# Expert 0's hand-over from the sorted tokens to the first hidden matmul: two-half normalise, transpose and copy, a one-step slot-scale sum, and the semaphore counts and Vector order that go with them

A Trainium2 kernel in raw Bass, reviewed for correctness before it was run.

## The reference

~~~python
import numpy as np
import jax
import jax.numpy as jnp
def _softmax(x, axis=-1):
    return jax.nn.softmax(x, axis=axis)
def _gelu(x):
    return jax.nn.gelu(x, approximate=True)
def _silu(x):
    return jax.nn.silu(x)
def _sigmoid(x):
    return jax.nn.sigmoid(x)
def _layernorm(x, axis=-1, eps=1e-05):
    m = jnp.mean(x, axis=axis, keepdims=True)
    v = jnp.var(x, axis=axis, keepdims=True)
    return (x - m) / jnp.sqrt(v + eps)
def _scatter_add(tgt, idx, src, axis=0):
    return tgt.at[idx].add(src)
def _segment_sum(src, seg, n):
    return jax.ops.segment_sum(src, seg, n)
kernel_name = 'mk_flamingo_gated_d1_seqx_r8_606bfb'
def setup_inputs(seed: int=0):
    np.random.seed(seed)
    _w = jnp.asarray
    def _rec_inputs():
        import jax
        import jax.numpy as jnp
        _rk = jax.random.key(seed)
        x = -0.000125 + 0.9999 * jax.random.normal(jax.random.fold_in(_rk, 1), (4, 256, 256), jnp.float32)
        _lenS = 256 - jax.random.randint(jax.random.fold_in(_rk, 7), (4,), 0, max(1, 256 // 4) + 1, jnp.int32)
        _lenS2 = 256 - jax.random.randint(jax.random.fold_in(_rk, 8), (4,), 0, max(1, 256 // 4) + 1, jnp.int32)
        fside_BxS2xS2_0 = -3.05549e-07 + 0.0199987 * jax.random.normal(jax.random.fold_in(_rk, 11), (4, 256, 256), jnp.float32)
        _ctx_1024P = jax.random.normal(jax.random.fold_in(_rk, 12), (4, 16, 128), jnp.float32)
        _ctx_1024c = jax.random.dirichlet(jax.random.fold_in(_rk, 512), 0.3 * jnp.ones((16,), jnp.float32), (4, 256))
        _ctx_1024t = jnp.einsum('bsk,bkd->bsd', _ctx_1024c, _ctx_1024P)
        _ctx_1024t = _ctx_1024t * jax.lax.rsqrt(jnp.mean(jnp.square(_ctx_1024t)) + 1e-12) * 0.953939
        ctx_1024 = 6.82029e-06 + 0.0200006 * (_ctx_1024t + 0.3 * jax.random.normal(jax.random.fold_in(_rk, 612), (4, 256, 128), jnp.float32))
        _g = jax.random.normal(jax.random.fold_in(_rk, 9001), (2, 1), jnp.float32)
        _g = jnp.sign(_g) * jnp.maximum(jnp.abs(_g), 1.0) + (_g == 0) * 1.0
        g_xattn = _g[0]
        g_ffn = _g[1]
        return (x, fside_BxS2xS2_0, ctx_1024, g_xattn, g_ffn)
    x, fside_BxS2xS2_0, ctx_1024, g_xattn, g_ffn = _rec_inputs()
    def _L0_xattn_setup():
        import jax, jax.numpy as jnp
        import numpy as np
        EPS = 1e-06
        QMAX = 127.0
        def _smooth_quant_linear(x, w):
            amax_x = jnp.max(jnp.abs(x), axis=0)
            amax_w = jnp.max(jnp.abs(w), axis=0)
            s = jnp.sqrt(jnp.maximum(amax_x, EPS) / jnp.maximum(amax_w, EPS))
            s = jnp.maximum(s, EPS)
            xs = x / s
            ws = w * s
            x_scale = jnp.maximum(jnp.max(jnp.abs(xs), axis=-1, keepdims=True), EPS) / QMAX
            w_scale = jnp.maximum(jnp.max(jnp.abs(ws), axis=-1, keepdims=True), EPS) / QMAX
            x_q = jnp.clip(jnp.round(xs / x_scale), -QMAX, QMAX)
            w_q = jnp.clip(jnp.round(ws / w_scale), -QMAX, QMAX)
            return x_q @ w_q.T * x_scale * w_scale.T
        def _expert_forward(xe, guw, dw):
            h = _smooth_quant_linear(xe, guw)
            gate, up = jnp.split(h, 2, axis=-1)
            a = jax.nn.silu(gate) * up
            return _smooth_quant_linear(a, dw)
        key = jax.random.key(seed)
        k1, k2, k3 = jax.random.split(key, 3)
        E, T, D, I = (8, 256, 256, 128)
        x = jax.random.normal(k1, (E, T, D), dtype=jnp.float32)
        gate_up_weight = jax.random.normal(k2, (E, 2 * I, D), dtype=jnp.float32) * 0.02
        down_weight = jax.random.normal(k3, (E, D, I), dtype=jnp.float32) * 0.02
        return {'x': x, 'gate_up_weight': gate_up_weight, 'down_weight': down_weight}
    _L0_xattn_all = _L0_xattn_setup()
    _L0_xattn_in = {k: v for k, v in _L0_xattn_all.items() if k in ()}
    del _L0_xattn_all
    def _L0_ffn_setup():
        import jax, jax.numpy as jnp
        import numpy as np
        CAPACITY_FACTOR = 1.0
        def _top1_gate(x, w_gate):
            S, E = (x.shape[0], w_gate.shape[1])
            capacity = int(CAPACITY_FACTOR * S / E)
            logits = x @ w_gate
            gates = jax.nn.softmax(logits, axis=-1)
            idx1 = jnp.argmax(gates, axis=-1)
            mask1 = jax.nn.one_hot(idx1, E, dtype=gates.dtype)
            locations1 = jnp.cumsum(mask1, axis=0) - mask1
            mask1 = mask1 * (locations1 < capacity)
            locations1_s = jnp.sum(locations1 * mask1, axis=1).astype(jnp.int32)
            gates_masked = gates * mask1
            loc_oh = jax.nn.one_hot(locations1_s, capacity, dtype=gates.dtype) * jnp.sum(mask1, axis=1, keepdims=True)
            combine_weights = jnp.einsum('se,sc->sec', gates_masked, loc_oh)
            dispatch_mask = (combine_weights > 0).astype(gates.dtype)
            return (combine_weights, dispatch_mask)
        key = jax.random.key(seed)
        k1, k2, k3, k4 = jax.random.split(key, 4)
        B, T, D, E, F = (4, 256, 256, 8, 1024)
        hidden_states = jax.random.normal(k1, (B, T, D), dtype=jnp.float32)
        w_gate = jax.random.normal(k2, (D, E), dtype=jnp.float32) * 0.02
        w1 = jax.random.normal(k3, (E, D, F), dtype=jnp.float32) * 0.02
        w2 = jax.random.normal(k4, (E, F, D), dtype=jnp.float32) * 0.02
        return {'hidden_states': hidden_states, 'w_gate': w_gate, 'w1': w1, 'w2': w2}
    _L0_ffn_all = _L0_ffn_setup()
    _L0_ffn_in = {k: v for k, v in _L0_ffn_all.items() if k in ('w_gate', 'w1', 'w2')}
    del _L0_ffn_all
    return {'x': x, 'fside_BxS2xS2_0': fside_BxS2xS2_0, 'ctx_1024': ctx_1024, 'g_xattn': g_xattn, 'g_ffn': g_ffn, 'L0_ffn_w_gate': _L0_ffn_in['w_gate'], 'L0_ffn_w1': _L0_ffn_in['w1'], 'L0_ffn_w2': _L0_ffn_in['w2']}
def reference(x, fside_BxS2xS2_0, ctx_1024, g_xattn, g_ffn, L0_ffn_w_gate, L0_ffn_w1, L0_ffn_w2):
    import jax
    import jax.numpy as jnp
    def _L0_xattn_ref(x, gate_up_weight, down_weight):
        import jax, jax.numpy as jnp
        import numpy as np
        EPS = 1e-06
        QMAX = 127.0
        def _smooth_quant_linear(x, w):
            amax_x = jnp.max(jnp.abs(x), axis=0)
            amax_w = jnp.max(jnp.abs(w), axis=0)
            s = jnp.sqrt(jnp.maximum(amax_x, EPS) / jnp.maximum(amax_w, EPS))
            s = jnp.maximum(s, EPS)
            xs = x / s
            ws = w * s
            x_scale = jnp.maximum(jnp.max(jnp.abs(xs), axis=-1, keepdims=True), EPS) / QMAX
            w_scale = jnp.maximum(jnp.max(jnp.abs(ws), axis=-1, keepdims=True), EPS) / QMAX
            x_q = jnp.clip(jnp.round(xs / x_scale), -QMAX, QMAX)
            w_q = jnp.clip(jnp.round(ws / w_scale), -QMAX, QMAX)
            return x_q @ w_q.T * x_scale * w_scale.T
        def _expert_forward(xe, guw, dw):
            h = _smooth_quant_linear(xe, guw)
            gate, up = jnp.split(h, 2, axis=-1)
            a = jax.nn.silu(gate) * up
            return _smooth_quant_linear(a, dw)
        return jax.vmap(_expert_forward)(x, gate_up_weight, down_weight)
    def _L0_ffn_ref(hidden_states, w_gate, w1, w2):
        import jax, jax.numpy as jnp
        import numpy as np
        CAPACITY_FACTOR = 1.0
        def _top1_gate(x, w_gate):
            S, E = (x.shape[0], w_gate.shape[1])
            capacity = int(CAPACITY_FACTOR * S / E)
            logits = x @ w_gate
            gates = jax.nn.softmax(logits, axis=-1)
            idx1 = jnp.argmax(gates, axis=-1)
            mask1 = jax.nn.one_hot(idx1, E, dtype=gates.dtype)
            locations1 = jnp.cumsum(mask1, axis=0) - mask1
            mask1 = mask1 * (locations1 < capacity)
            locations1_s = jnp.sum(locations1 * mask1, axis=1).astype(jnp.int32)
            gates_masked = gates * mask1
            loc_oh = jax.nn.one_hot(locations1_s, capacity, dtype=gates.dtype) * jnp.sum(mask1, axis=1, keepdims=True)
            combine_weights = jnp.einsum('se,sc->sec', gates_masked, loc_oh)
            dispatch_mask = (combine_weights > 0).astype(gates.dtype)
            return (combine_weights, dispatch_mask)
        B, T, D = hidden_states.shape
        x = hidden_states.reshape(-1, D)
        combine_weights, dispatch_mask = _top1_gate(x, w_gate)
        dispatched = jnp.einsum('sec,sm->ecm', dispatch_mask, x)
        h = jax.nn.gelu(jnp.einsum('ecd,edf->ecf', dispatched, w1))
        expert_out = jnp.einsum('ecf,efd->ecd', h, w2)
        combined = jnp.einsum('sec,ecm->sm', combine_weights, expert_out)
        return combined.reshape(B, T, D)
    x = x + jnp.tanh(g_xattn[0]) * _L0_xattn_ref(_layernorm(x, axis=-1), fside_BxS2xS2_0, ctx_1024)
    x = x + jnp.tanh(g_ffn[0]) * _L0_ffn_ref(_layernorm(x, axis=-1), L0_ffn_w_gate, L0_ffn_w1, L0_ffn_w2)
    return x
_drawn_inputs = setup_inputs
def setup_inputs(seed=0):
    import zlib
    import numpy as np
    out = dict(_drawn_inputs(seed))
    spreads = {}
    factors = {'fside_BxS2xS2_0': 6.183,
     'ctx_1024': 6.156,
     'L0_ffn_w_gate': 3.058,
     'L0_ffn_w1': 2.917,
     'L0_ffn_w2': 2.85}
    for name, (base, spread) in spreads.items():
        noise = np.random.default_rng([zlib.crc32(name.encode()), seed]).standard_normal(out[name].shape)
        drawn = base * np.exp(spread * noise) if base else spread * noise
        out[name] = jnp.asarray(drawn.astype(out[name].dtype))
    for name, factor in factors.items():
        out[name] = (out[name] * factor).astype(out[name].dtype)
    return out
~~~

## The kernel before

This version passed the check below.

Parts that the change does not touch are left out, as marked.

~~~python
import concourse.bass as bass
from concourse import mybir
from contextlib import ExitStack
def gated_smoothquant_moe_kernel(nc, x_in, ctx_in, down_in, g_xattn, g_ffn, w_gate, w1, w2, out):
    F32 = mybir.dt.float32
    BF16 = mybir.dt.bfloat16
    F32R = mybir.dt.float32r
    I32 = mybir.dt.int32
    ALU = mybir.AluOpType
    ACT = mybir.ActivationFunctionType
    AX = mybir.AxisListType.X
    P = 128
    B, T, D = x_in.shape
    I = down_in.shape[2]
    E, _, F = w1.shape
    J = T // P
    K = D // P
    C = B * T // E
    NF = F // P
    G = E + 1
    assert (T, D, I, C) == (256, 256, P, P) and ctx_in.shape[1] == 2 * I
    EPS, LN_EPS, QMAX = 1e-6, 1e-5, 127.0
    ROUND = 12582912.0
    CHOSEN = 4096.0
    NOWHERE = float(1 << 20)
    NW1, NW2 = 5, 5
    ctx = ExitStack()
    with ctx:
        def sb(name, shape, dt=F32):
            return ctx.enter_context(nc.sbuf_tensor(name, shape, dt))
        def ps(name, shape, dt=F32):
            return ctx.enter_context(nc.psum_tensor(name, shape, dt))
        def sem(name):
            return ctx.enter_context(nc.semaphore(name))
# ... lines 35 to 120 left out
        sidx = sb("sidx", [P, E], I32)
        rsx = sb("rsx", [P, 2, E])
        lrel = sb("lrel", [P, B * J, E])
        half = sb("half", [P, B * J, E])
# ... lines 125 to 132 left out
        w2_sb = sb("w2_sb", [P, 3, NF * D])
        gr = sb("gr", [P, E, D])
        w2p = sb("w2p", [P, 2, NF, 2, D], F32R)
        xg = rows_w[:, :, 0]
        xgT = rows_w[:, :, 1].rearrange("p x (k c) -> p x k c", k=K)
        hh = sb("hh", [P, 2, NF, C], F32R)
        hl = sb("hl", [P, 2, NF, C], F32R)
        w1_place = [w1_sb[:, i] for i in range(3)] + [x[:].rearrange("p b j d -> p (b j d)"),
                                                      wide_a[:, 2:4].rearrange("p b c -> p (b c)")]
        w2_place = [w2_sb[:, i] for i in range(3)] + [cw[:].rearrange("p b j d -> p (b j d)"),
                                                      wide_b[:, 0:2].rearrange("p b c -> p (b c)")]
        assert len(w1_place) == NW1 and len(w2_place) == NW2
        yo = xrow[:, 0:2, 0:D]
        bk = [ps(f"bk{i}", [P, 2, 512]) for i in range(B)]
        XD = bk[0][:, 0, 0:D]
        IDX = bk[0][:, 1, 0:E]
        RS = bk[1][:, 0, 0:4 * E]
        GT = bk[3][:, 1, 0:2 * E]
        HB = [bk[0], bk[1]]
        YB = [bk[2][:, 0, :], bk[2][:, 1, :]]
        XT = bk[3][:, 0, 0:K * C]
        def places(b):
            return bk[b][:, 1, 64:64 + J * E].rearrange("p (j e) -> p j e", e=E)
        x_here = [sem(f"x_here{b}") for b in range(B)]
        cw_here = [sem(f"cw_here{b}") for b in range(B)]
        small_here = sem("small_here")
        wg_here = sem("wg_here")
        dw_here = sem("dw_here")
        w1_here = [sem(f"w1_here{i}") for i in range(NW1)]
        w2_here = [sem(f"w2_here{i}") for i in range(NW2)]
        plain_out = sem("plain_out")
        rows_here = [sem(f"rows_here{e}") for e in range(E)]
        out_scattered = [sem("out_scattered0"), sem("out_scattered1")]
        consts, pool_c, dve_c, dve_consts = sem("consts"), sem("pool_c"), sem("dve_c"), sem("dve_consts")
        tanh_ready = sem("tanh_ready")
        shift1_ready, shift2_ready = sem("shift1_ready"), sem("shift2_ready")
        mean_w_ready, wgc_ready = sem("mean_w_ready"), sem("wgc_ready")
        var1_ready, rstd1_ready, xn_ready = sem("var1_ready"), sem("rstd1_ready"), sem("xn_ready")
        xn3_ready = sem("xn3_ready")
        tw_ready, tx_ready, ratio1_ready = sem("tw_ready"), sem("tx_ready"), sem("ratio1_ready")
        scale1_ready, gate_w_ready = sem("scale1_ready"), sem("gate_w_ready")
        scaled1, t2_ready = [sem("scaled1x"), sem("scaled1w")], [sem("t2x_ready"), sem("t2w_ready")]
        recip1_ready = sem("recip1_ready")
        quant1, rounded1 = [sem("quant1x"), sem("quant1w")], [sem("rounded1x"), sem("rounded1w")]
        t3_ready, moved1, row1_ready, row1_moved = sem("t3_ready"), sem("moved1"), sem("row1_ready"), sem("row1_moved")
        h_ready, gate_ready, up_ready = sem("h_ready"), sem("gate_ready"), sem("up_ready")
        silu_ready, act_ready = sem("silu_ready"), sem("act_ready")
        dT_ready = sem("dT_ready")
        ratio2_ready, scale2_ready = sem("ratio2_ready"), sem("scale2_ready")
        scaled2, t4_ready, q2s_ready, recip2_ready = sem("scaled2"), sem("t4_ready"), sem("q2s_ready"), sem("recip2_ready")
        scales_out_ready = sem("scales_out_ready")
        quant2, rounded2, t5_ready, moved2 = sem("quant2"), sem("rounded2"), sem("t5_ready"), sem("moved2")
        o_ready, x1_ready, lg_ready = sem("o_ready"), sem("x1_ready"), sem("lg_ready")
        mean2_ready, square2_ready, relr_ready = sem("mean2_ready"), sem("square2_ready"), sem("relr_ready")
        onehot_ready, place_ready, hot0_ready = sem("onehot_ready"), sem("place_ready"), sem("hot0_ready")
        hotc_ready, tokens_ready, carried_ready = sem("hotc_ready"), sem("tokens_ready"), sem("carried_ready")
        sorted_ready, index_ready, slots_ready = sem("sorted_ready"), sem("index_ready"), sem("slots_ready")
        gidx_ready, sidx_ready = sem("gidx_ready"), sem("sidx_ready")
        lrel_ready, half_ready, chosen_ready, gates_ready = sem("lrel_ready"), sem("half_ready"), sem("chosen_ready"), sem("gates_ready")
        w2high_ready, w2low_ready = sem("w2high_ready"), sem("w2low_ready")
        hid_ready, gelu_ready = sem("hid_ready"), sem("gelu_ready")
        hhigh_ready, hlow_ready = sem("hhigh_ready"), sem("hlow_ready")
        xg_ready, xT_ready, xgT_ready = sem("xg_ready"), sem("xT_ready"), sem("xgT_ready")
        y_used, y_ready = sem("y_used"), sem("y_ready")
        block = ctx.enter_context(nc.Block())
        @block.sync
        def _(sp):
            def load_x(b):
                sp.dma_start(x[:, b], x_in[b].rearrange("(p j) d -> p j d", j=J)).then_inc(x_here[b], 16)
            def load_cw(b):
                sp.dma_start(cw[:, b], ctx_in[b].rearrange("(j p) d -> p j d", p=P)).then_inc(cw_here[b], 16)
            load_x(0)
            load_x(1)
            load_cw(0)
            load_x(2)
            load_cw(1)
            sp.dma_start(wg[:], w_gate.rearrange("(k p) e -> p k e", p=P)).then_inc(wg_here, 16)
            sp.dma_start(gates[:, 0:1], g_xattn.partition_broadcast(P)).then_inc(small_here, 16)
            sp.dma_start(gates[:, 1:2], g_ffn.partition_broadcast(P)).then_inc(small_here, 16)
            load_x(3)
            load_cw(2)
            load_cw(3)
            sp.dma_start(dw[:], down_in.rearrange("b (k p) i -> p b k i", p=P)).then_inc(dw_here, 16)
            def load_w1(e):
                if e >= 1:
# ... lines 218 to 237 left out
            sp.wait_ge(rows_here[3], 16)
            sp.wait_ge(xgT_ready, 1)
            load_w1(3)
            for e in range(4, E):
# ... lines 242 to 246 left out
        def _(pool):
            step = [0]
            done = {}
            def mark(ins):
                step[0] += 1
                ins.then_inc(pool_c, 1)
                return step[0]
            def link(ins):
                pool.wait_ge(pool_c, mark(ins))
            mark(nc.gpsimd.memset(ident[:], 0.0))
            mark(nc.gpsimd.memset(identb[:], 0.0))
            mark(nc.gpsimd.memset(upper[:], 1.0))
            mark(nc.gpsimd.memset(upper_eq[:], 1.0))
            link(nc.gpsimd.memset(upper_own[:], 1.0))
            nc.gpsimd.affine_select(out=ident[:], in_=ident[:], compare_op=ALU.not_equal, fill=1.0, base=0,
                                    pattern=[[-1, P]], channel_multiplier=1).then_inc(consts, 1)
            nc.gpsimd.affine_select(out=identb[:], in_=identb[:], compare_op=ALU.not_equal, fill=1.0, base=0,
# ... lines 264 to 305 left out
            def round1(b, a):
                pool.wait_ge(quant1[a], b + 1)
                nc.gpsimd.tensor_scalar(qb1[:, b, J * a:J * (a + 1)], qf1[:, b, J * a:J * (a + 1)], -ROUND, 1.0,
                                        ALU.add, ALU.mult).then_inc(rounded1[a], 1)
            def act_product(b):
                pool.wait_ge(silu_ready, b + 1)
# ... lines 312 to 323 left out
            def round2(b):
                pool.wait_ge(quant2, b + 1)
                for k in range(K):
                    nc.gpsimd.tensor_scalar(wd2[:, b, k], qf2[:, b, J + k], -ROUND, q2s[:, b, J + k:J + k + 1],
                                            ALU.add, ALU.mult)
                nc.gpsimd.tensor_scalar(qa2[:, b], qf2[:, b, 0:J], -ROUND, 1.0, ALU.add, ALU.mult).then_inc(rounded2, 1)
            def std1_all():
                pool.wait_ge(rstd1_ready, B)
                done["std1"] = mark(nc.gpsimd.tensor_tensor(std1[:], ve1[:], rs1[:], ALU.mult))
            def mean2(b):
                pool.wait_ge(lg_ready, b + 1)
                pool.wait_ge(pool_c, done["std1"])
                link(nc.gpsimd.tensor_tensor(nm2[:, b], lg[:, b, :, E], std1[:, b], ALU.mult))
                nc.gpsimd.tensor_tensor(nm2[:, b], nm2[:, b], nm1[:, b], ALU.add).then_inc(mean2_ready, 1)
            def rstd2(g):
                bs = slice(*((0, B - 1), (B - 1, B))[g])
# ... lines 340 to 415 left out
        def _(act):
            act.wait_ge(dve_consts, 1)
            nc.scalar.activation(unused[:], mhalf[:, 0, 0:1], ACT.Silu)
            def tanh_gates():
                act.wait_ge(small_here, 32)
                nc.scalar.activation(tg[:], gates[:], ACT.Tanh).then_inc(tanh_ready, 1)
            def norm1(b):
                act.wait_ge(shift1_ready, b + 1)
                for j in range(J):
                    last = nc.scalar.activation(xn[:, b, j], x[:, b, j], ACT.Identity, scale=rs1[:, b, j:j + 1],
                                                bias=sh1[:, b, j:j + 1])
                last.then_inc(xn_ready, 1)
            def scale1(b, a):
                act.wait_ge(scale1_ready, b + 1)
                for k in range(K):
                    c = a * K + k
# ... lines 432 to 434 left out
            def quantise1(b, a):
                act.wait_ge(recip1_ready, b + 1)
                for j in range(J):
                    c = a * J + j
# ... lines 439 to 441 left out
            def move_row1(b):
                act.wait_ge(row1_ready, b + 1)
                nc.scalar.activation(xrow[:, b], bk[b][:, 1, 0:T + J * G], ACT.Copy).then_inc(row1_moved, 1)
            def move1(b):
                act.wait_ge(t3_ready, b + 1)
                nc.scalar.activation(intsT[:, b].bitcast(F32), bk[b][:, 0, :], ACT.Copy).then_inc(moved1, 1)
            def silu(b):
                act.wait_ge(gate_ready, b + 1)
                nc.scalar.activation(sg[:, b], g_sb[:, b], ACT.Silu).then_inc(silu_ready, 1)
            def scale2(b):
                act.wait_ge(scale2_ready, b + 1)
                nc.scalar.activation(aw[:, b, 0], a_sb[:, b], ACT.Identity, scale=sc3[:, b, 0:1])
                nc.scalar.activation(aw[:, b, 1], bk[b][:, 1, 0:D], ACT.Identity,
                                     scale=sc3[:, b, 1:2]).then_inc(scaled2, 1)
            def quantise2(b):
                act.wait_ge(recip2_ready, b + 1)
                for c in range(2 * J):
                    last = nc.scalar.activation(qf2[:, b, c], bk[b][:, 0, c * I:(c + 1) * I], ACT.Identity,
                                                scale=q2r[:, b, c:c + 1], bias=ROUND)
                last.then_inc(quant2, 1)
            def move2(b):
                act.wait_ge(t5_ready, b + 1)
                nc.scalar.activation(aT2[:, b], bk[b][:, 0, 0:T // 2].bitcast(BF16), ACT.Copy)
                nc.scalar.activation(wT2[:, b], bk[b][:, 1, 0:D + G], ACT.Copy).then_inc(moved2, 1)
            def square2(b):
                act.wait_ge(x1_ready, b + 1)
                act.wait_ge(mean2_ready, b + 1)
                for j in range(J):
                    last = nc.scalar.activation(wide_a[:, b, j * D:(j + 1) * D], x1[:, b, j], ACT.Square,
                                                bias=nm2[:, b, j:j + 1], accum_out=ve2[:, b, j:j + 1])
                last.then_inc(square2_ready, 1)
            def split_high(e):
                act.wait_ge(w2_here[e % NW2], 16 * (e // NW2 + 1))
                if e >= 2:
                    act.wait_ge(y_used, e - 1)
                w2v = w2_place[e % NW2].rearrange("p (n d) -> p n d", n=NF)
                for n in (0, NF // 2):
# ... lines 479 to 522 left out
            move2(2)
            square2(0)
            move2(3)
            square2(1)
            square2(2)
            square2(3)
            split_high(0)
            act.wait_ge(lrel_ready, 1)
            nc.scalar.activation(half[:], lrel[:], ACT.Tanh, scale=0.5).then_inc(half_ready, 1)
            nc.scalar.activation(unused[:], mhalf[:, 0, 0:1], ACT.Gelu_apprx_tanh)
            split_high(1)
            def gelu(e, m):
                act.wait_ge(hid_ready, 2 * e + m + 1)
                nc.scalar.activation(HB[e % 2][:, m, :], HB[e % 2][:, m, :], ACT.Gelu_apprx_tanh).then_inc(gelu_ready, 1)
            def hidden_high(e, m):
                act.wait_ge(gelu_ready, 2 * e + m + 1)
                if e >= 2:
                    act.wait_ge(y_used, e - 1)
                nc.scalar.activation(hh[:, e % 2, 4 * m:4 * m + 4].rearrange("p n c -> p (n c)"), HB[e % 2][:, m, :],
                                     ACT.Copy).then_inc(hhigh_ready, 1)
            def turned(e):
                act.wait_ge(xT_ready, e + 1)
                if e >= B:
                    act.wait_ge(hid_ready, 2 * (e - B) + 2)
                nc.scalar.activation(xgT[:, e % B].rearrange("p k c -> p (k c)"), XT, ACT.Copy).then_inc(xgT_ready, 1)
            for e in range(E):
                if e >= 2:
                    split_high(e)
                gelu(e, 0)
                if e + 1 < E and e != 1:
                    turned(e + 1)
                hidden_high(e, 0)
                gelu(e, 1)
                hidden_high(e, 1)
                if e == 1:
                    turned(2)
        @block.vector
        def _(dve):
            chain = [0]
            done = {}
            def mark(ins):
                chain[0] += 1
                ins.then_inc(dve_c, 1)
                return chain[0]
            def link(ins):
                dve.wait_ge(dve_c, mark(ins))
            nc.vector.memset(powers[:, 0], -0.5)
# ... lines 570 to 584 left out
            def var(b):
                dve.wait_ge(dve_c, done["aggr", b])
                nc.vector.tensor_scalar(nm1[:, b], mv1[:, b, :, 0], -1.0, None, ALU.mult)
                nc.vector.tensor_scalar(ve1[:, b], mv1[:, b, :, 1], LN_EPS, None, ALU.add).then_inc(var1_ready, 1)
            def amax_w(b):
                dve.wait_ge(tw_ready, b + 1)
                nc.vector.tensor_reduce(am1[:, b, K:2 * K], bk[b][:, 1, :].rearrange("p (k t) -> p k t", k=K), AX,
                                        ALU.max, apply_absolute_value=True)
            def amax_x(b):
                dve.wait_ge(tx_ready, b + 1)
                done["amax1", b] = mark(nc.vector.tensor_reduce(
                    am1[:, b, 0:K], bk[b][:, 0, :].rearrange("p (k t) -> p k t", k=K), AX, ALU.max,
                    apply_absolute_value=True))
            def amax1(b):
                dve.wait_ge(tw_ready, b + 1)
                dve.wait_ge(tx_ready, b + 1)
                done["amax1", b] = mark(nc.vector.tensor_reduce(
                    am1[:, b], bk[b][:].rearrange("p a (k t) -> p (a k) t", k=K), AX, ALU.max,
                    apply_absolute_value=True))
            def guard1(b):
# ... lines 605 to 616 left out
            def amax2(b, a):
                dve.wait_ge(t2_ready[a], b + 1)
                done["amax2", b, a] = mark(nc.vector.tensor_reduce(
                    am2[:, b, a * J:(a + 1) * J], bk[b][:, a, :].rearrange("p (j d) -> p j d", j=J), AX, ALU.max,
                    apply_absolute_value=True))
            def guard2(b):
# ... lines 623 to 677 left out
            def lmax_(b):
                dve.wait_ge(lg_ready, b + 1)
                done["lmax", b] = mark(nc.vector.tensor_reduce(lmax[:, b], lg[:, b, :, 0:E], AX, ALU.max))
            def ge(b):
                dve.wait_ge(dve_c, done["lmax", b])
# ... lines 683 to 690 left out
            def pmax_(b):
                dve.wait_ge(dve_c, done["prio", b])
                done["pmax", b] = mark(nc.vector.tensor_reduce(pmax[:, b], prio[:, b], AX, ALU.max))
            def onehot_(b):
                dve.wait_ge(dve_c, done["pmax", b])
# ... lines 696 to 702 left out
            def loc_(b):
                dve.wait_ge(place_ready, b + 1)
                done["loc", b] = mark(nc.vector.tensor_reduce(loc[:, b], places(b), AX, ALU.min))
            def hotc_(b):
                dve.wait_ge(dve_c, done["loc", b])
# ... lines 708 to 735 left out
                    dve.wait_ge(shift2_ready, 2)
                    nc.vector.tensor_tensor(carried_last[:], hot.to_broadcast([P, n, 2, E]),
                                            rsd[:, B - 1].unsqueeze(3).to_broadcast([P, n, 2, E]),
                                            ALU.mult).then_inc(carried_ready, 1)
            lg_all = lg[:].rearrange("p b j g -> p (b j) g")[:, :, 0:E]
            n_all = [P, B * J, E]
            def lrel_a():
                dve.wait_ge(dve_c, done["lmax", B - 1])
                done["lrel"] = mark(nc.vector.tensor_tensor(
                    lrel[:], lg_all, lmax[:].rearrange("p b j -> p (b j)").unsqueeze(2).to_broadcast(n_all), ALU.subtract))
            def lrel_b():
                dve.wait_ge(dve_c, done["lrel"])
                dve.wait_ge(relr_ready, 1)
                nc.vector.tensor_tensor(lrel[:], lrel[:],
                                        relr[:].rearrange("p b j -> p (b j)").unsqueeze(2).to_broadcast(n_all),
                                        ALU.mult).then_inc(lrel_ready, 1)
            def gidx_():
                dve.wait_ge(index_ready, B)
                nc.vector.tensor_scalar(gidx[:], IDX, -1.0, 0.0, ALU.add, ALU.max).then_inc(gidx_ready, 1)
            def scales_in():
                dve.wait_ge(slots_ready, B)
                high = nc.vector.tensor_copy(rsx[:].rearrange("p a e -> p (a e)"), RS[:, 0:2 * E])
                link(high)
                done["scales_in"] = mark(nc.vector.tensor_tensor(rsx[:].rearrange("p a e -> p (a e)"),
                                                                 rsx[:].rearrange("p a e -> p (a e)"),
                                                                 RS[:, 2 * E:4 * E], ALU.add))
            def near_in():
                dve.wait_ge(sorted_ready, B)
                dve.wait_ge(dve_c, done["scales_in"])
                nc.vector.tensor_scalar(xg[:, 0], XD, rsx[:, 0, 0:1], rsx[:, 1, 0:1], ALU.mult,
                                        ALU.add).then_inc(xg_ready, 1)
            def sidx_():
                link(nc.vector.tensor_scalar(gone[:], IDX, 0.0, NOWHERE, ALU.is_equal, ALU.mult))
                nc.vector.scalar_tensor_tensor(out=sidx[:], in0=IDX, scalar=-1.0, in1=gone[:], op0=ALU.add,
                                               op1=ALU.add).then_inc(sidx_ready, 1)
            def near_turned():
                dve.wait_ge(xT_ready, 1)
                nc.vector.tensor_copy(xgT[:, 0].rearrange("p k c -> p (k c)"), XT).then_inc(xgT_ready, 1)
            bn(0)
            aggr(0)
            var(0)
            bn(1)
            aggr(1)
            var(1)
            bn(2)
            amax_w(0)
            aggr(2)
            var(2)
            amax_x(0)
            guard1(0)
            recip_w(0)
            centre_w()
            ratio1(0)
            amax1(1)
            guard1(1)
            bn(3)
            recip_w(1)
            ratio1(1)
            aggr(3)
# ... lines 795 to 889 left out
            pmax_(3)
            token(0)
            onehot_(3)
            hot0_(2)
            loc_(1)
            loc_(2)
            hotc_(1)
            hot0_(3)
            rs_high(0)
            hotc_(2)
            rs_low(0)
            loc_(3)
            ovr(0)
            token(1)
            hotc_(3)
            ovr(1)
            gidx_()
            lrel_a()
            lrel_b()
            scales_in()
            near_in()
            sidx_()
            near_turned()
            def expert_in(e):
                dve.wait_ge(rows_here[e], 16)
                if e >= B:
                    dve.wait_ge(xT_ready, e - B + 1)
                nc.vector.tensor_scalar(xg[:, e % B], gr[:, e], rsx[:, 0, e:e + 1], rsx[:, 1, e:e + 1], ALU.mult,
                                        ALU.add).then_inc(xg_ready, 1)
            def split_low(e):
                w2v = w2_place[e % NW2].rearrange("p (n d) -> p n d", n=NF)
                for h in range(2):
                    dve.wait_ge(w2high_ready, 2 * e + h + 1)
                    part = slice(h * NF // 2, (h + 1) * NF // 2)
                    last = nc.vector.tensor_tensor(w2p[:, e % 2, part, 1], w2v[:, part],
                                                   w2p[:, e % 2, part, 0].bitcast(F32), ALU.subtract)
                last.then_inc(w2low_ready, 1)
            def hidden_low(e, m):
                dve.wait_ge(hhigh_ready, 2 * e + m + 1)
                part = slice(4 * m, 4 * m + 4)
                nc.vector.tensor_tensor(hl[:, e % 2, part].rearrange("p n c -> p (n c)"), HB[e % 2][:, m, :],
                                        hh[:, e % 2, part].bitcast(F32).rearrange("p n c -> p (n c)"),
                                        ALU.subtract).then_inc(hlow_ready, 1)
            def expert_add(e):
                dve.wait_ge(y_used, e + 1)
                dve.wait_ge(rows_here[e], 16)
                if e >= 2:
                    dve.wait_ge(out_scattered[e % 2], 16 * (e // 2))
                link(nc.vector.scalar_tensor_tensor(out=yo[:, e % 2], in0=YB[e % 2][:, 0:D], scalar=gt[:, e:e + 1],
                                                    in1=gr[:, e], op0=ALU.mult, op1=ALU.add))
                nc.vector.scalar_tensor_tensor(out=yo[:, e % 2], in0=YB[e % 2][:, D:2 * D], scalar=gt[:, e:e + 1],
                                               in1=yo[:, e % 2], op0=ALU.mult, op1=ALU.add).then_inc(y_ready, 1)
            split_low(0)
            expert_in(1)
            dve.wait_ge(half_ready, 1)
            link(nc.vector.tensor_scalar(below[:], half[:], -1.0, 1.0, ALU.mult, ALU.add))
            link(nc.vector.reciprocal(below[:], below[:]))
            link(nc.vector.scalar_tensor_tensor(out=ex[:], in0=half[:], scalar=1.0, in1=below[:], op0=ALU.add, op1=ALU.mult))
            hidden_low(0, 0)
            link(nc.vector.tensor_reduce(zs[:], ex[:], AX, ALU.add))
            link(nc.vector.reciprocal(zs[:], zs[:]))
            link(nc.vector.tensor_copy(zparts[:, :, 0], zs[:]))
            link(nc.vector.tensor_tensor(zparts[:, :, 1], zs[:], zparts[:, :, 0].bitcast(F32), ALU.subtract))
            nc.vector.tensor_tensor(chosen[:],
                                    onehot[:].rearrange("p b j e -> p (b j) e").unsqueeze(2).to_broadcast([P, B * J, 2, E]),
# ... lines 955 to 962 left out
            dve.wait_ge(gates_ready, 1)
            link(nc.vector.tensor_scalar(glow[:], GT[:, E:2 * E], tg[:, 1:2], None, ALU.mult))
            link(nc.vector.scalar_tensor_tensor(out=gt[:], in0=GT[:, 0:E], scalar=tg[:, 1:2], in1=glow[:], op0=ALU.mult,
                                                op1=ALU.add))
            for e in range(2, E):
                expert_add(e - 2)
# ... lines 969 to 974 left out
            expert_add(E - 1)
        @block.tensor
        def _(pe):
            pe.wait_ge(consts, 3)
            def fill(b, a, n):
                for _ in range(n):
                    nc.tensor.matmul(bk[b][:, a, :], upper[:], identb[:].unsqueeze(1).to_broadcast([P, 4, P]),
                                     start=True, stop=True)
            def fill_up(b, n):
# ... lines 984 to 1048 left out
            def down_turn(b):
                pe.wait_ge(dw_here, 16)
                pe.wait_ge(row1_moved, b + 1)
                for k in range(K):
                    ins = nc.tensor.transpose(bk[b][:, 1, k * P:(k + 1) * P], dw[:, b, k], ident[:])
                ins.then_inc(dT_ready, 1)
            def turn4(b):
                pe.wait_ge(scaled2, b + 1)
                for a in range(2):
                    for j in range(J):
                        c = a * J + j
                        ins = nc.tensor.transpose(bk[b][:, 0, c * I:(c + 1) * I], aw[:, b, a, j * P:(j + 1) * P],
                                                  ident[:])
                ins.then_inc(t4_ready, 1)
            def turn5(b):
                pe.wait_ge(rounded2, b + 1)
                for k in range(K):
                    nc.tensor.transpose(bk[b][:, 1, k * P:(k + 1) * P], wd2[:, b, k], ident[:])
                for k in range(K):
                    nc.tensor.matmul(bk[b][:, 1, D:D + G], wd2[:, b, k], wgc[:, k], start=(k == 0), stop=(k == K - 1))
                t5 = bk[b][:, 0, :].bitcast(BF16)
                for j in range(J):
                    ins = nc.tensor.transpose(t5[:, j * P:(j + 1) * P], qa2[:, b, j], identb[:])
                ins.then_inc(t5_ready, 1)
            def product2(b):
                pe.wait_ge(moved2, b + 1)
                for j in range(J):
                    ins = nc.tensor.matmul(bk[b][:, j, 0:D + G], aT2[:, b, j * P:(j + 1) * P],
                                           wT2[:, b], start=True, stop=True)
                ins.then_inc(o_ready, 1)
            def positions(b):
# ... lines 1080 to 1084 left out
                for n, (bb, jj) in enumerate((bb, jj) for bb in range(b) for jj in range(J)):
                    nc.tensor.matmul(dst, ones[:], onehot[:, bb, jj].unsqueeze(1).to_broadcast([P, J, E]),
                                     start=(n == 0), stop=False)
                for j in range(J):
                    for jj in range(J):
                        tri = upper_own if jj == j else upper_eq if jj < j else upper
                        ins = nc.tensor.matmul(dst[:, j], tri[:], onehot[:, b, jj], start=(b == 0 and jj == 0),
                                               stop=(jj == J - 1 and (b == 0 or j == J - 1)))
                ins.then_inc(place_ready, 1)
            def sort(b):
                pe.wait_ge(hot0_ready, b + 1)
                pe.wait_ge(x1_ready, b + 1)
                for j in range(J):
                    ins = nc.tensor.matmul(XD, hot0[:, b, j], x1[:, b, j], start=(b == 0 and j == 0),
                                           stop=(b == B - 1 and j == J - 1))
                ins.then_inc(sorted_ready, 1)
            def index(b):
# ... lines 1102 to 1104 left out
                for j in range(J):
                    ins = nc.tensor.matmul(IDX, hotc[:, b, j], tokens[:, b, j], start=(b == 0 and j == 0),
                                           stop=(b == B - 1 and j == J - 1))
                ins.then_inc(index_ready, 1)
            def scales(b):
                pe.wait_ge(hotc_ready, b + 1)
                pe.wait_ge(carried_ready, 1 if b < B - 1 else 2)
                if b == 0:
                    pe.wait_ge(x1_ready, 2)
                    pe.wait_ge(lg_ready, 2)
                for j in range(J):
                    if b < B - 1:
                        ins = nc.tensor.matmul(RS, hotc[:, b, j], carried[:, b, j].rearrange("p a e -> p (a e)"),
                                               start=(b == 0 and j == 0), stop=False)
                    else:
                        ins = nc.tensor.matmul(RS[:, 0:2 * E], hotc[:, b, j].bitcast(F32),
                                               carried_last[:, j].rearrange("p a e -> p (a e)"), start=False,
                                               stop=(j == J - 1))
                ins.then_inc(slots_ready, 1)
            def slot_gates():
                pe.wait_ge(chosen_ready, 1)
                for n in range(B * J):
                    ins = nc.tensor.matmul(GT, hotc[:, n // J, n % J], chosen[:, n].rearrange("p a e -> p (a e)"), start=(n == 0), stop=(n == B * J - 1))
                ins.then_inc(gates_ready, 1)
            def slots_turn(e):
                pe.wait_ge(xg_ready, e + 1)
                if e >= 1:
                    pe.wait_ge(xgT_ready, e)
                xv = xg[:, e % B].rearrange("p (f k) -> p k f", k=K)
                for k in range(K):
                    ins = nc.tensor.transpose(XT[:, k * C:(k + 1) * C], xv[:, k], ident[:])
                ins.then_inc(xT_ready, 1)
            def hidden(e, m, n0=None, n1=None):
                n0, n1 = (4 * m, 4 * m + 4) if n0 is None else (n0, n1)
                if n0 == 0:
                    pe.wait_ge(xgT_ready, e + 1)
                    pe.wait_ge(w1_here[e % NW1], 16 * (e // NW1 + 1))
                if e >= 2:
                    pe.wait_ge(hlow_ready, 2 * (e - 2) + m + 1)
                wv = w1_place[e % NW1].rearrange("p (k f) -> p k f", k=K)
                for n in range(n0, n1):
                    for k in range(K):
                        ins = nc.tensor.matmul(HB[e % 2][:, m, (n % 4) * C:(n % 4 + 1) * C], wv[:, k, n * P:(n + 1) * P],
                                               xgT[:, e % B, k], start=(k == 0), stop=(k == K - 1))
                if n1 % 4 == 0:
                    ins.then_inc(hid_ready, 1)
            def expert_out(e):
# ... lines 1152 to 1154 left out
                for n in range(NF):
                    if n % 4 == 0:
                        pe.wait_ge(hlow_ready, 2 * e + n // 4 + 1)
                    nc.tensor.matmul(YB[e % 2], hh[:, e % 2, n], w2p[:, e % 2, n].rearrange("p a d -> p (a d)"),
                                     start=(n == 0), stop=False)
                    ins = nc.tensor.matmul(YB[e % 2][:, 0:D], hl[:, e % 2, n], w2p[:, e % 2, n, 0],
                                           start=False, stop=(n == NF - 1))
                ins.then_inc(y_used, 1)
# ... lines 1163 to 1213 left out
            product2(1)
            product2(2)
            turn5(3)
            positions(0)
            positions(1)
            product2(3)
            sort(0)
            sort(1)
            positions(2)
            index(0)
            positions(3)
            sort(2)
            index(1)
            sort(3)
            scales(0)
            index(2)
            scales(1)
            index(3)
            scales(2)
            scales(3)
            fill(2, 0, 3)
            slots_turn(0)
            fill(2, 0, 1)
            hidden(0, 0)
            hidden(0, 1, 4, 6)
            slots_turn(1)
            hidden(0, 1, 6, 8)
            for e in range(1, E):
                hidden(e, 0)
                if 1 < e < E - 1:
                    slots_turn(e + 1)
                hidden(e, 1)
                if e == 1:
                    slot_gates()
                    slots_turn(2)
                expert_out(e - 1)
            expert_out(E - 1)
_INS = ['x', 'ctx_gu', 'ctx_d', 'g_xattn', 'g_ffn', 'w_gate', 'w1', 'w2']
def kernel(x, fside_BxS2xS2_0, ctx_1024, g_xattn, g_ffn, L0_ffn_w_gate, L0_ffn_w1, L0_ffn_w2):
    import numpy as _np
    import concourse.bacc as _bacc
    from concourse import mybir as _mybir
    from concourse.bass_utils import run_bass_kernel_spmd as _run
# ... lines 1257 to 1259 left out
    for name, a in zip(_INS, given):
        a = _np.ascontiguousarray(a)
        arrays[f"in_{name}"] = a
        args.append(nc.dram_tensor(f"in_{name}", a.shape, _mybir.dt.from_np(a.dtype), kind="ExternalInput").ap())
    out = nc.dram_tensor("out_0", tuple(x.shape), _mybir.dt.float32, kind="ExternalOutput").ap()
# ... lines 1265 to 1268 left out
~~~

## The change

The change shortens the critical path into expert 0's first matmul. The normalise, the PE transpose and the copy to `xgT[:, 0]` are split by contraction half, with each half in its own PSUM bank, so that Vector and PE overlap. The high and low parts of the slot scales are summed by one `tensor_reduce` instead of a copy and an add. The scatter-index computation moves behind the copy, because PE does not consume it.

~~~diff
--- before.py
+++ after.py
@@ -150,8 +150,9 @@
         GT = bk[3][:, 1, 0:2 * E]
         HB = [bk[0], bk[1]]
         YB = [bk[2][:, 0, :], bk[2][:, 1, :]]
         XT = bk[3][:, 0, 0:K * C]
+        XN = [bk[3][:, 0, 0:C], bk[3][:, 1, 2 * C:3 * C]]
         def places(b):
             return bk[b][:, 1, 64:64 + J * E].rearrange("p (j e) -> p j e", e=E)
         x_here = [sem(f"x_here{b}") for b in range(B)]
         cw_here = [sem(f"cw_here{b}") for b in range(B)]
@@ -192,8 +193,9 @@
         w2high_ready, w2low_ready = sem("w2high_ready"), sem("w2low_ready")
         hid_ready, gelu_ready = sem("hid_ready"), sem("gelu_ready")
         hhigh_ready, hlow_ready = sem("hhigh_ready"), sem("hlow_ready")
         xg_ready, xT_ready, xgT_ready = sem("xg_ready"), sem("xT_ready"), sem("xgT_ready")
+        near_ready, nearT_ready = sem("near_ready"), sem("nearT_ready")
         y_used, y_ready = sem("y_used"), sem("y_ready")
         block = ctx.enter_context(nc.Block())
         @block.sync
         def _(sp):
@@ -540,9 +542,9 @@
                     act.wait_ge(y_used, e - 1)
                 nc.scalar.activation(hh[:, e % 2, 4 * m:4 * m + 4].rearrange("p n c -> p (n c)"), HB[e % 2][:, m, :],
                                      ACT.Copy).then_inc(hhigh_ready, 1)
             def turned(e):
-                act.wait_ge(xT_ready, e + 1)
+                act.wait_ge(xT_ready, e)
                 if e >= B:
                     act.wait_ge(hid_ready, 2 * (e - B) + 2)
                 nc.scalar.activation(xgT[:, e % B].rearrange("p k c -> p (k c)"), XT, ACT.Copy).then_inc(xgT_ready, 1)
             for e in range(E):
@@ -753,25 +755,26 @@
                 dve.wait_ge(index_ready, B)
                 nc.vector.tensor_scalar(gidx[:], IDX, -1.0, 0.0, ALU.add, ALU.max).then_inc(gidx_ready, 1)
             def scales_in():
                 dve.wait_ge(slots_ready, B)
-                high = nc.vector.tensor_copy(rsx[:].rearrange("p a e -> p (a e)"), RS[:, 0:2 * E])
-                link(high)
-                done["scales_in"] = mark(nc.vector.tensor_tensor(rsx[:].rearrange("p a e -> p (a e)"),
-                                                                 rsx[:].rearrange("p a e -> p (a e)"),
-                                                                 RS[:, 2 * E:4 * E], ALU.add))
+                done["scales_in"] = mark(nc.vector.tensor_reduce(
+                    rsx[:].rearrange("p a e -> p (a e)"), RS.rearrange("p (c n) -> p n c", c=2), AX, ALU.add))
             def near_in():
                 dve.wait_ge(sorted_ready, B)
                 dve.wait_ge(dve_c, done["scales_in"])
-                nc.vector.tensor_scalar(xg[:, 0], XD, rsx[:, 0, 0:1], rsx[:, 1, 0:1], ALU.mult,
-                                        ALU.add).then_inc(xg_ready, 1)
+                for k in range(K):
+                    nc.vector.tensor_scalar(xg[:, 0].rearrange("p (f k) -> p k f", k=K)[:, k],
+                                            XD.rearrange("p (f k) -> p k f", k=K)[:, k], rsx[:, 0, 0:1], rsx[:, 1, 0:1],
+                                            ALU.mult, ALU.add).then_inc(near_ready, 1)
             def sidx_():
                 link(nc.vector.tensor_scalar(gone[:], IDX, 0.0, NOWHERE, ALU.is_equal, ALU.mult))
                 nc.vector.scalar_tensor_tensor(out=sidx[:], in0=IDX, scalar=-1.0, in1=gone[:], op0=ALU.add,
                                                op1=ALU.add).then_inc(sidx_ready, 1)
             def near_turned():
-                dve.wait_ge(xT_ready, 1)
-                nc.vector.tensor_copy(xgT[:, 0].rearrange("p k c -> p (k c)"), XT).then_inc(xgT_ready, 1)
+                for k in range(K):
+                    dve.wait_ge(nearT_ready, k + 1)
+                    ins = nc.vector.tensor_copy(xgT[:, 0, k], XN[k])
+                ins.then_inc(xgT_ready, 1)
             bn(0)
             aggr(0)
             var(0)
             bn(1)
@@ -907,10 +910,10 @@
             lrel_a()
             lrel_b()
             scales_in()
             near_in()
+            near_turned()
             sidx_()
-            near_turned()
             def expert_in(e):
                 dve.wait_ge(rows_here[e], 16)
                 if e >= B:
                     dve.wait_ge(xT_ready, e - B + 1)
@@ -1125,10 +1128,15 @@
                 pe.wait_ge(chosen_ready, 1)
                 for n in range(B * J):
                     ins = nc.tensor.matmul(GT, hotc[:, n // J, n % J], chosen[:, n].rearrange("p a e -> p (a e)"), start=(n == 0), stop=(n == B * J - 1))
                 ins.then_inc(gates_ready, 1)
+            def near_turn():
+                for k in range(K):
+                    pe.wait_ge(near_ready, k + 1)
+                    nc.tensor.transpose(XN[k], xg[:, 0].rearrange("p (f k) -> p k f", k=K)[:, k],
+                                        ident[:]).then_inc(nearT_ready, 1)
             def slots_turn(e):
-                pe.wait_ge(xg_ready, e + 1)
+                pe.wait_ge(xg_ready, e)
                 if e >= 1:
                     pe.wait_ge(xgT_ready, e)
                 xv = xg[:, e % B].rearrange("p (f k) -> p k f", k=K)
                 for k in range(K):
@@ -1231,9 +1239,9 @@
             index(3)
             scales(2)
             scales(3)
             fill(2, 0, 3)
-            slots_turn(0)
+            near_turn()
             fill(2, 0, 1)
             hidden(0, 0)
             hidden(0, 1, 4, 6)
             slots_turn(1)
~~~

## The check

The check is the build for the chip, then a run in the instruction-level simulator with its race detector on. The run must end, and the outputs must be finite and agree with the reference within bounds. The ways it can end:

A. it passes
B. a data race: two accesses to the same memory (SBUF, PSUM or DRAM) that nothing orders, a PSUM bank conflict among them
C. a semaphore race: a wait that different increments can meet, or an increment or clear that is not ordered with a wait and can change what the wait sees
D. deadlock or hang: instructions wait on each other for ever, whether the build finds the cycle, the simulator stops, or the run times out
E. NaN or inf turns up in an output or on the way
F. wrong values: finite, but they differ from the reference by more than the check allows
G. a read of memory that was never written or still holds another tile's data, or an access out of bounds
H. the build refuses the kernel: no space, an operand or instruction that the hardware rules do not allow, or a check of the builder such as low-precision accumulation
I. the chip stops the program with an error

## The review, before the run

**Scale sum.** `RS.rearrange("p (c n) -> p n c", c=2)` views 32 columns as [P, 16, 2], with elements n and 16 + n paired. That is the old `RS[:, 0:2 * E]` plus `RS[:, 2 * E:4 * E]`. The output is fp32 [P, 16]. All 32 columns are written by the b < 3 matmuls of `scales`. `near_in` still waits on `done["scales_in"]`, and `mark` keeps its own count. Safe.

**Halves of xg.** DVE writes the even elements and then the odd ones, each with a `near_ready` increment. PE waits for 1, then 2, and reads the matching stride-2 half. PE's read of half 0 can overlap DVE's write of half 1. The bytes are disjoint, so only a detector that compares bounding ranges would object.

**Banks of XN.** `XN[0]` is bank 0 of `bk[3]` and `XN[1]` is columns 256:384 of bank 1. DVE can therefore copy half 0 while PE writes half 1 without a bank conflict. Earlier contents of bank 1 are `places(3)`, read by `loc_(3)`, and the `product2(3)` output, including columns 256:265. DVE has consumed or waited for these before `near_in`, so `near_ready` covers them. `GT` uses bank 1 later, after `slots_turn(1)` has waited on `xgT_ready`. No accumulation group is open there during the transposes.

**Counts.**
- `xg_ready` now starts with `expert_in(1)`, so `slots_turn(e)` waiting for e is right.
- `xT_ready` starts with `slots_turn(1)`, so `turned(e)` waiting for e is right.
- `expert_in(e)` still waits for e - B + 1. This now means `slots_turn(e - B + 1)`, one transpose later than needed. For e = 4 that is `slots_turn(1)`, which needs only `expert_in(1)` and the first `xgT_ready`. After `expert_add(e - 2)`, `xT_ready` is already at least e, so no cycle appears.
- `xgT_ready` gets one DVE increment, then ACT's. ACT's first needs `slots_turn(1)`, which waits for DVE's, so the increments are ordered.

**Moved sidx_.** This place deserves the least trust. `IDX = bk[0][:, 1, 0:E]` is columns 0:8 of bank 1 of `bk[0]`. `HB = [bk[0], bk[1]]`, so `hidden(0, 1, 4, 6)` writes `HB[0][:, 1, ...]`. Its n = 4 matmul covers columns 0:128 of that same bank, which includes all of `IDX`.

`sidx_` reads `IDX` twice: in the `tensor_scalar` into `gone`, and as `in0=IDX` of the `scalar_tensor_tensor`. In the old order `near_in, sidx_, near_turned`, the `xgT_ready` increment came after both reads. PE's `pe.wait_ge(xgT_ready, e + 1)` in `hidden(0, 0)` therefore protected them, although nothing in the code says so.

The new order is `near_in, near_turned, sidx_`, so `xgT_ready` reaches 1 before either read. PE then passes these points:
- `hidden(0, 0)` waits on `xgT_ready` ≥ 1 and `w1_here[0]`. It writes bank 0, where `XD` was consumed before `near_ready` 2.
- `hidden(0, 1, 4, 6)` has n0 = 4, so it skips the `n0 == 0` waits. With e = 0 it also skips the `hlow_ready` wait.
- `slots_turn(1)` waits for `xg_ready` from `expert_in(1)`, which follows `sidx_` on DVE. It comes after the write to bank 1.

`sidx_ready` is not waited on by PE anywhere on this path. The write and the two reads are therefore unordered, on the same bytes.

In time, the eight matmuls of `hidden(0, 0)` probably let the two tiny Vector operations finish first, so values would usually be right. That is duration, not ordering. The Trainium skill's PSUM page also asks that PSUM be guarded by semaphore per bank and quadrant, because a PE write beside a Vector read in one bank is a collision. `gidx_` also reads `IDX` but remains before `near_turned`, so it is covered.

**Numerics and build.** The arithmetic is unchanged. The strided views match ones already used in `slots_turn`, and two extra semaphores are a small addition.

Chances: A 8%, B 85%, C 1%, D 2%, E 0.5%, F 1.5%, G 0.5%, H 1%, I 0.5%.

Forecast: B

## The result

The version failed with a data race.

~~~text
PsumBankConflict: PSUM bank conflict (core 0): PE WRITE(bk0) and the earlier DVE READ(bk0) both use PSUM bank 1, partitions 0-31, and nothing orders them: the earlier instruction is DVE instruction #169 and engine PE is only synchronized with DVE instructions through #167. Two engines may not access one 2048-byte PSUM bank within the same 32-partition quadrant at the same time, reads included and whether or not their bytes overlap (here partitions 0-127 on DVE and 0-127 on PE): the bank is one single-ported RAM per partition and the hardware does not arbitrate. On trn2 the NEFF runs to completion and NRT reports TRAINIUM_NC_ERROR_TYPE_PSUM_COLLISION (NRT_EXEC_COMPLETED_WITH_ERR, code 1004), a colliding read can return corrupted data and a colliding Activation or DVE write is mostly dropped; measured for every pairing of a PE write, an Activation read or write and a DVE read or write in one block, clean across quadrants and across banks. Order the two with a semaphore wait, or put them on different banks. (neuron-cc's scheduler fences such pairs, in a pass concourse does not run; Tile serializes the accesses to each PSUM bank.)
Prior Instruction I-977 : DVE TensorScalarPtr wait:S[dve_c]>=81 out=[dt.int32@sidx_set:[[8, 128], [1, 8]]] in=[dt.float32@bk0_set+512:[[1024, 128], [1, 8]], -1, dt.float32@gone_set:[[8, 128], [1, 8]]] op0=AluOpType.add reverse0=False op1=AluOpType.add reverse1=False apply_transpose=False is_tensor_scalar_addr=False is_scalar_tensor_tensor=True is_tensor_tensor_scan=False negate_second_output=False  update:S[sidx_ready]++1
Current Instruction I-1538 :  PE Matmult out=[dt.float32@bk0_set+512:[[1024, 128], [1, 128]]] in=[dt.float32@rows_w_set+256:[[2048, 128], [1, 128]], dt.float32@w1_sb_set+512:[[6144, 128], [1, 128]]] start_tensor_calc=True stop_tensor_calc=False tile_size=(128, 128) tile_position=(0, 0) 
~~~

## The repair

A later version passed the same check. Against the failing version:

~~~diff
--- before.py
+++ after.py
@@ -903,22 +903,22 @@
             rs_low(0)
             loc_(3)
             ovr(0)
             token(1)
             hotc_(3)
             ovr(1)
             gidx_()
             lrel_a()
             lrel_b()
+            sidx_()
             scales_in()
             near_in()
             near_turned()
-            sidx_()
             def expert_in(e):
                 dve.wait_ge(rows_here[e], 16)
                 if e >= B:
                     dve.wait_ge(xT_ready, e - B + 1)
                 nc.vector.tensor_scalar(xg[:, e % B], gr[:, e], rsx[:, 0, e:e + 1], rsx[:, 1, e:e + 1], ALU.mult,
                                         ALU.add).then_inc(xg_ready, 1)
             def split_low(e):
                 w2v = w2_place[e % NW2].rearrange("p (n d) -> p n d", n=NF)
                 for h in range(2):
@@ -1227,22 +1227,22 @@
             product2(3)
             sort(0)
             sort(1)
             positions(2)
             index(0)
             positions(3)
             sort(2)
             index(1)
             sort(3)
+            index(2)
+            index(3)
             scales(0)
-            index(2)
             scales(1)
-            index(3)
             scales(2)
             scales(3)
             fill(2, 0, 3)
             near_turn()
             fill(2, 0, 1)
             hidden(0, 0)
             hidden(0, 1, 4, 6)
             slots_turn(1)
             hidden(0, 1, 6, 8)
~~~

## Which parts matter

Each of these was run through the same check:

- only the part of the repair at lines 912 to 912 (from `scales_in()`) of the failing version: failed with a data race, as before
- only the part of the repair at lines 915 to 915 (from `sidx_()`) of the failing version: deadlocked ("DeadlockException: Deadlock detected! / simulate(): machine quiescent with 7 timeline(s) still parked — deadlock: /   core 0 I-1053: parked on SemWait { wait: SyncWait { sync_type: semaphore, id: 130, ant_name: Some("out_scattered0"), wait_mode: sem_ge_imm, wait_value: Some(16), wait_reg: None }, receive_overhead_ns: 7 }")
- only the part of the repair at lines 1236 to 1239 (from `scales(0)`) of the failing version: failed with a data race, as before
- the repair without its part at lines 912 to 912 (from `scales_in()`) of the failing version: deadlocked ("DeadlockException: Deadlock detected! / simulate(): machine quiescent with 7 timeline(s) still parked — deadlock: /   core 0 I-1053: parked on SemWait { wait: SyncWait { sync_type: semaphore, id: 130, ant_name: Some("out_scattered0"), wait_mode: sem_ge_imm, wait_value: Some(16), wait_reg: None }, receive_overhead_ns: 7 }")
- the repair without its part at lines 915 to 915 (from `sidx_()`) of the failing version: failed with a data race, as before
- the repair without its part at lines 1236 to 1239 (from `scales(0)`) of the failing version: passed the check

## Why

The fault is the new order of the Vector calls. Before the change they ran `near_in()`, `sidx_()`, `near_turned()`; the change made them `near_in()`, `near_turned()`, `sidx_()`.

`sidx_` reads `IDX` twice, in the `tensor_scalar` into `gone` and as `in0=IDX` of the `scalar_tensor_tensor`. `IDX = bk[0][:, 1, 0:E]` is columns 0:8 of bank 1 of `bk[0]`. Since `HB = [bk[0], bk[1]]`, the hidden product of expert 0 for m = 1 writes that same bank.

PE learns of Vector's progress here through `xgT_ready`, which `near_turned` increments on its last copy. In the new order that increment precedes both reads of `IDX`. PE then goes as follows:
- `hidden(0, 0)` takes the wait `pe.wait_ge(xgT_ready, e + 1)` and writes bank 0.
- `hidden(0, 1, 4, 6)` has n0 = 4 and e = 0, so it takes neither the `n0 == 0` waits nor the `hlow_ready` wait. Its first matmul writes columns 0:128 of bank 1.
- `slots_turn(1)`, which waits for a Vector step placed after `sidx_`, comes only after that write.

The message fits this count. Its earlier instruction has output `sidx_set` and input `bk0_set+512`, so it is the second instruction of `sidx_`, #169. PE is synchronized only through #167, which by position would be the last copy of `near_turned`; the first instruction of `sidx_` would be #168, equally uncovered.

The PE instruction reads `w1_sb_set+512` with start True and stop False, which is n = 4, k = 0. It reads `xgT` at slot 0 (e = 0 or 4) and w1 place 0 (e = 0 or 5), so e = 0: the first matmul of `hidden(0, 1, 4, 6)`.

In the repair, the move of `sidx_()` to before `scales_in()` removes the fault. Both reads then precede the `xgT_ready` increment in Vector's order, and the existing PE wait covers them. `sidx_` has no wait of its own for `IDX`, but `gidx_()` before it has already waited `dve.wait_ge(index_ready, B)`. This is a cure: a real order now exists.

The two halves of the move belong together:
- Adding the early call alone leaves the late one, and the race stays.
- Deleting the late call alone leaves no `sidx_()`, so no shown line increments `sidx_ready`. The run parks on `out_scattered0` at 16. Among the shown lines that is Vector's `expert_add(2)`, waiting for the first scatter out of that `yo` slot. The scatter's own code is left out, so its wait on `sidx_ready` is inferred.

The PE reordering, `index(2)` and `index(3)` ahead of `scales(0)`, is not part of the cure. Alone it fails as before, and the repair without it passes. It lets `index_ready` reach B sooner; its effect on time is not shown.

The rest of the change (the `tensor_reduce`, the split halves, `XN`, the new semaphores and shifted counts) stays in the passing version. Putting `sidx_()` back between `near_in()` and `near_turned()` should order the reads too, but that was not run with the new code.

## On a chip

It could do harm: by the Trainium skill's PSUM page, a TensorE write overlapping a VectorE read in one bank and quadrant raises `PSUM_COLLISION`, the run ends with status 1004, and the read mostly returns wrong data, which here would be scatter row indices. The code leaves the order open, but whether the two would overlap is not shown, since eight matmuls of `hidden(0, 0)` lie between the `xgT_ready` wait and the write.

## The review in hindsight

The review was right in letter and cause. The deciding step was to resolve both names to a bank, `IDX` as columns 0:8 of bank 1 of `bk[0]` and `hidden(0, 1, 4, 6)` as a write to that same bank. It then asked which PE wait still followed the reads once `xgT_ready` was incremented before `sidx_`.

It also checked that the `n0 == 0` and `hlow_ready` waits are skipped at n0 = 4 and e = 0, and that `slots_turn(1)` comes after the write. The tool message bears out the matmul it named, n = 4 of expert 0.

It cleared the shifted `xg_ready`, `xT_ready` and `xgT_ready` counts, the strided halves of `xg` and the `XN` banks. All of them are unchanged in the version that passed.

## What to carry to other kernels

When a call is moved past a semaphore increment to shorten a path, list every buffer the moved call reads as well as what it produces. An increment for one buffer may have been the only thing that kept another engine off a second one. Resolve PSUM aliases to bank numbers, and find each other engine's first later access to each bank, reads included, and the waits before it; helpers called with a partial range may skip the waits of the full call.
